# A change to a kernel

A Trainium2 kernel in raw Bass. Each change is traced through the code before it is run; then its result is given, and at the end why.

## The inputs

From the reference program:

~~~python
kernel_name = 'mk_decoder_preln_d1_seqx_r8_90b70a'
~~~

The reference program's inputs, by name, type and shape:

~~~text
x: float32 [8, 56, 128]
ctx_1024: float32 [8, 1500, 128]
L0_attn_W_kv: float32 [128, 32]
L0_attn_g_kv: float32 [32]
L0_attn_W_kdec: float32 [32, 128]
L0_attn_W_vdec: float32 [32, 128]
L0_attn_W_q: float32 [128, 64]
L0_attn_W_qdec: float32 [64, 128]
L0_attn_W_krope: float32 [128, 512]
L0_attn_W_qrope: float32 [64, 512]
L0_attn_W_o: float32 [128, 128]
L0_xattn_projection: float32 [32, 128]
L0_ffn_W_router: float32 [128, 8]
L0_ffn_W_up: float32 [8, 128, 512]
L0_ffn_W_down: float32 [8, 512, 128]
L0_ffn_W_sh_up: float32 [128, 512]
L0_ffn_W_sh_down: float32 [512, 128]
~~~

## The kernel

This version passes the check below. Parts that the changes do not touch are left out, as marked.

~~~python
from contextlib import ExitStack
import concourse.bass as bass
from concourse import mybir
import numpy as np
F32 = mybir.dt.float32
F32R = mybir.dt.float32r
U32 = mybir.dt.uint32
ALU = mybir.AluOpType
ACT = mybir.ActivationFunctionType
AX_X = mybir.AxisListType.X
B, T, D = 8, 56, 128
H, HD, RD = 16, 8, 32
KVR, QR = 32, 64
L, M = 1500, 32
E, HID = 8, 512
LN_EPS, RMS_EPS, XN_EPS, TOPK_EPS = 1e-5, 1e-6, 1e-6, 1e-6
SLOT = 64
PAIRS = B // 2
QK = HD + RD
HP = H // 2
VW = HD + 1
NT = B * T
GR = 4
CT = -(-L // 128)
GL = CT * 32
CW = D + 2
RING = 3
WRING = 3
CHUNKS = HID // 128
NCH = (E + 1) * CHUNKS
PIECE = 6
NPC = NCH // PIECE
PPP = 2 * NPC // PAIRS
AHEAD = 3
TAIL = 2
FIRST = CHUNKS - TAIL
NSP = NCH - TAIL
DONE = (B - 2) * T
LATE = 2
LATE_AT = (13, 20)
LOW_AT = (5, 19, 24)
SQUARED = (0, 1, 6, 7)
OUT_AT = (5, 12, 13, 17, 21, 25, 29, 33)
ADD_AT = (13, 15, 18, 22, 26, 30, 34)
WARM = 2
WARM_YT = 1
WARM_Y3, WARM_GATE = 5, 2
NEG = -3.0e38
W128 = dict(xpad=PAIRS * 128, ident=128, wkv=KVR, wq=QR, proj=M, krope=H * RD, wo=D, router=E, mask=T, cos=RD, sin=RD, iota=E)
COL = {}
for _k, _n in W128.items():
    COL[_k] = (sum(v for v in list(W128.values())[:len(COL)]), _n)
N_X = W128["xpad"]
N_A = N_X + sum(W128[k] for k in ("ident", "wkv", "wq", "proj"))
N_W = sum(W128.values())
def decoder_layer(nc, pack128, wqcat, pack32, ctx_nat, ctx_tr, w_up, w_down, share, out):
    with ExitStack() as stack:
        def sb(name, shape, dt=F32):
            return stack.enter_context(nc.sbuf_tensor(name, shape, dt))
        def sem(name):
            return stack.enter_context(nc.semaphore(name))
        pk = sb("pk", [128, N_W])
# ... lines 63 to 81 left out
        kvrs = sb("kvrs", [128, PAIRS])
# ... lines 83 to 85 left out
        qtok = sb("qtok", [128, H, SLOT])
        ktok = sb("ktok", [128, H, SLOT])
        qT = sb("qT", [128, HP, 128])
        kT = sb("kT", [128, HP, 128])
# ... lines 90 to 92 left out
        pT = sb("pT", [128, HP, 128])
        rs = sb("rs", [128, H])
        at = sb("at", [128, H, HD])
        atT = sb("atT", [128, 128])
        x1 = sb("x1", [128, PAIRS, 128])
        y2 = sb("y2", [128, 128])
        y2T = sb("y2T", [128, 128])
# ... lines 100 to 115 left out
        gate, sel = (late[:, PAIRS * 128 + a * PAIRS * E:PAIRS * 128 + b * PAIRS * E].rearrange("p (k q e) -> p k q e", k=b - a, q=PAIRS)
                     for a, b in ((0, 3), (3, 8)))
        wkey = late[:, 0:H * QK].rearrange("p (h d) -> p h d", h=H)
        wkvg = late[0:KVR, H * QK:H * QK + 128]
        RA = stack.enter_context(nc.psum_tensor("RA", [128, 2, 512], F32))
        RB = stack.enter_context(nc.psum_tensor("RB", [128, 2, 512], F32))
        M0 = stack.enter_context(nc.psum_tensor("M0", [128, 512], F32))
        X0 = stack.enter_context(nc.psum_tensor("X0", [128, 512], F32))
        C0 = stack.enter_context(nc.psum_tensor("C0", [128, 512], F32))
        K0 = stack.enter_context(nc.psum_tensor("K0", [128, 512], F32))
        cb = craw[:, 0:E * NT].rearrange("p (e t) -> p e t", e=E)
        hf = craw[:, E * NT:(E + 4) * NT].rearrange("p (k t) -> p k t", k=4)
        rl = [a[:, :, :].rearrange("p h d -> p (h d)")[:, 0:NT] for a in rt]
        ot = qT[:, :, :].rearrange("p j t -> p (j t)")[:, 0:2 * NT].rearrange("p (k t) -> p k t", k=2)
        cT = kT[0:E, 0:4, :]
        acc = kT[:, 4:8, :].rearrange("p q (i t) -> p (q i) t", i=2)
        accv = acc[:, :, 0:T]
        he = craw[:, (E + 4) * NT:(E + 4) * NT + TAIL * B * SLOT].rearrange("p (k b t) -> p k b t", k=TAIL, b=B)
        fin = y1
        wde = qtok[:, :, :].rearrange("p h d -> p (h d)")[:, 0:TAIL * 128].rearrange("p (k d) -> p k d", k=TAIL)
        rt0q = [rt[0], sm[:, :, :, :].rearrange("p o j t -> p (o j t)")[:, 0:H * RD].rearrange("p (h d) -> p h d", h=H)]
        kvt, kvsq, kvn = (x1[:, k, :].rearrange("p (q d) -> p q d", q=PAIRS) for k in range(3))
        ctxn = craw[:, RING * GR * GL:].rearrange("p (r d) -> p r d", r=RING)
        ctxtv = craw[:, 0:RING * GR * GL].rearrange("p (r g t) -> p r g t", r=RING, g=GR)
        ubank = [RA[:, 0, :], RA[:, 1, :], RB[:, 0, :], RB[:, 1, :], M0[:, :]]
        UB = len(ubank)
        obank = [C0[:, :], K0[:, :], X0[:, :]]
        lbank = [C0[:, :], K0[:, :]]
        def source(c):
            return c if c < FIRST else c + TAIL if c < NSP else c - NSP + FIRST
        def expert(c):
            return 0 if c < FIRST else 1 + (c - FIRST) // CHUNKS
        def opens(c):
            return c == 0 or (c >= FIRST and (c - FIRST) % CHUNKS == 0)
        def closes(c):
            return c == FIRST - 1 or (c >= FIRST and (c - FIRST) % CHUNKS == CHUNKS - 1)
        def loads(k):
            return k // WRING + 1 + (k >= NPC and k % WRING == NPC % WRING)
        def on_pool(c):
            return c % 8 in (1, 5, 7) and c < NSP - 1
        def in_bank(c):
            return AHEAD <= c < NSP and not on_pool(c)
        def full(c, t):
            return ubank[c % UB][:, t] if in_bank(c) else hf[:, c % 4, t]
        def nth(c):
            return c + AHEAD
        def piece(n):
            return n if n < AHEAD else n - AHEAD
        def span(n):
            return slice(0, DONE) if n < AHEAD else slice(DONE, NT) if piece(n) < AHEAD else slice(0, NT)
        def low_count(n):
            return sum(on_pool(piece(k)) == on_pool(piece(n)) for k in range(n + 1))
        def wait_low(engine, n):
            engine.wait_ge(S["hlp"] if on_pool(piece(n)) else S["hlv"], low_count(n))
        def products(n):
            return n + 1 - sum(k in SQUARED for k in range(n + 1))
        def wait_full(engine, n):
            if n in SQUARED:
                engine.wait_ge(S["sq"], SQUARED.index(n) + 1)
            else:
                engine.wait_ge(S["h"], products(n))
        def pieces(k):
            j = k % NPC
            return slice(j * PIECE, min((j + 1) * PIECE, NCH if k < NPC else NSP))
        def raw(k):
            at_k = pieces(k)
            return wraw[:, k % WRING, 0:at_k.stop - at_k.start, :]
        def tiles(b):
            return ctxn[:, b % RING, :].rearrange("p (j d) -> p j d", j=CT)
        def col(name):
            a, n = COL[name]
            return pk[:, a:a + n]
        ident = col("ident")
        xin = col("xpad").rearrange("p (q d) -> p q d", q=PAIRS)
        s_x, s_inA, s_inB, s_inC, s_out = sem("s_x"), sem("s_inA"), sem("s_inB"), sem("s_inC"), sem("s_out")
        s_share, s_wde = sem("s_share"), sem("s_wde")
        s_cb = [sem("s_cb0"), sem("s_cb1")]
        s_cn = [sem(f"s_cn{i}") for i in range(RING)]
        s_ct = [sem(f"s_ct{i}") for i in range(RING)]
        s_w = [sem(f"s_w{i}") for i in range(WRING)]
        names = """pads ones qcT qcp qTv ln_stat ln_mean ln_eps ln_pow y1 yT qc kvtok kvcp kvsq kvss kvms kvpow kvn kvtp kvnT v vv
            wkt wkg wab wkey pq kr pk rq rc rk qadd kadd qtp ktp qT kT sc idm smx sub prb ptp pT pv rsum atn atp atT wo x1 y2 y2tp y2T
            pj rfqp rfq xo den drec x2 y3 y3tp y3T y3l cs rf rft ck kvs wh wl lg en one prbs topv topx topf dsum drc selc cmb
            cmtp cT up rl h sq hh hlv hlp dn ot acc0 accp dl fin fin2""".split()
        S = {n: sem("s_" + n) for n in names}
        block = stack.enter_context(nc.Block())
        @block.sync
        def _(sp):
            sp.dma_start(pk[:, 0:N_X], pack128[:, 0:N_X]).then_inc(s_x, 16)
            sp.dma_start(pk[:, N_X:N_A], pack128[:, N_X:N_A]).then_inc(s_inA, 16)
            sp.dma_start(pk[:, N_A:N_W], pack128[:, N_A:N_W]).then_inc(s_inB, 16)
            for g in range(2):
                sp.dma_start(wqc[g * QR:(g + 1) * QR, :], wqcat[:, g * 8 * QK:(g + 1) * 8 * QK]).then_inc(s_inC, 16)
            sp.dma_start(p32[:, :], pack32).then_inc(s_inC, 16)
            def context_t(b):
                if b >= RING:
                    sp.wait_ge(S["cs"], b - RING + 1)
                sp.dma_start(ctxtv[:, b % RING, :, :], ctx_tr[b]).then_inc(s_ct[b % RING], 16)
            def context_n(b):
                if b >= RING:
                    sp.wait_ge(S["ck"], b - RING + 1)
                sp.dma_start(ctxn[:, b % RING, :], ctx_nat[b]).then_inc(s_cn[b % RING], 16)
            def weights(k):
                if k >= WRING:
                    sp.wait_ge(S["wl"], k - WRING + 1)
                a, b = pieces(k).start, pieces(k).stop
                if k < NPC:
                    sp.dma_start(raw(k), w_up[:, a:b, :]).then_inc(s_w[k % WRING], 16)
                    return
                if k == NPC:
                    sp.dma_start(raw(k)[:, 0:FIRST, :], w_down[:, 0:FIRST, :]).then_inc(s_w[k % WRING], 16)
                    a = FIRST
                sp.dma_start(raw(k)[:, a - pieces(k).start:, :], w_down[:, a + TAIL:b + TAIL, :]).then_inc(s_w[k % WRING], 16)
# ... lines 229 to 264 left out
        def _(pe):
            def slots(a, b):
                return a[:, b // 2, (b % 2) * SLOT:(b % 2) * SLOT + SLOT]
            def ctx_scores(b):
                pe.wait_ge(s_ct[b % RING], 16 * (b // RING + 1))
                if b >= 1:
                    pe.wait_ge(S["rf"], b)
                for g in range(GR):
                    mm = pe.matmul(C0[M * g:M * (g + 1), 0:GL], col("proj"), ctxtv[:, b % RING, g, :], start=True, stop=True)
                mm.then_inc(S["cs"], 1)
            def ctx_sums(b):
                pe.wait_ge(S["rft"], b + 1)
                pe.wait_ge(s_cn[b % RING], 16 * (b // RING + 1))
                if b >= 1:
                    pe.wait_ge(S["kvs"], b)
                for j in range(CT):
                    g = j % GR
                    mm = pe.matmul(K0[M * g:M * (g + 1), 0:D + 1], rft[:, b % 2, j, :], tiles(b)[:, j, 0:D + 1],
                                   start=(j < GR), stop=(j >= CT - GR))
                mm.then_inc(S["ck"], 1)
            def keep_warm(n, bank=K0):
                for _ in range(n):
                    pe.matmul(bank[:, 0:128], ident, ident, start=True, stop=True)
            def queries(p):
                if p >= 1:
                    pe.wait_ge(S["sub"], 2 * p)
                for g in range(2):
                    mm = pe.matmul(RA[:, g, 0:8 * QK], qcT[g * QR:(g + 1) * QR, p, :], wqc[g * QR:(g + 1) * QR, :], start=True, stop=True)
                mm.then_inc(S["pq"], 1)
            def key_heads(g):
                return RB[:, g, 0:8 * QK].rearrange("p (h d) -> p h d", h=8)
            def queries_turned(p):
                if p == 0:
                    pe.wait_ge(S["pads"], 2)
                pe.wait_ge(S["qadd"], p + 1)
                pe.wait_ge(S["rq"], 3 * (p + 1))
                for j in range(HP):
                    mm = pe.transpose(RA[:, j // 4, (j % 4) * 128:(j % 4 + 1) * 128],
                                      qtok[:, 2 * j:2 * j + 2, :].rearrange("p h d -> p (h d)"), ident)
                mm.then_inc(S["qtp"], 1)
            def all_keys(p):
                pe.wait_ge(S["wkey"], 2)
                pe.wait_ge(S["kT"], 2 * p)
                for g in range(2):
                    mm = pe.matmul(RB[:, g, 0:8 * QK], yT[:, p, :], wkey[:, 8 * g:8 * g + 8, :].rearrange("p h d -> p (h d)"),
                                   start=True, stop=True)
                mm.then_inc(S["kr"], 1)
            def rope_keys(p):
                for g in range(2):
                    mm = pe.matmul(key_heads(g)[:, :, HD:QK], yT[:, p, :], col("krope")[:, g * 256:(g + 1) * 256], start=True, stop=True)
                mm.then_inc(S["kr"], 1)
            def content_keys(p):
                for g in range(2):
                    mm = pe.matmul(key_heads(g)[:, :, 0:HD], kvnT[:, p, :], p32[:, g * 64:(g + 1) * 64], start=True, stop=True)
                mm.then_inc(S["pk"], 1)
            def keys_turned(p):
                if p == 0:
                    pe.wait_ge(S["rk"], 3)
                else:
                    pe.wait_ge(S["pT"], 2 * p)
                for j in range(HP):
                    if j % (HP // 2) == 0:
                        pe.wait_ge(S["kadd"], 2 * p + 1 + j // (HP // 2))
                    mm = pe.transpose(RB[:, j // 4, (j % 4) * 128:(j % 4 + 1) * 128],
                                      ktok[:, 2 * j:2 * j + 2, :].rearrange("p h d -> p (h d)"), ident)
                    if j % (HP // 2) == HP // 2 - 1:
                        mm.then_inc(S["ktp"], 1)
            def masked_scores(p):
                if p >= 1:
                    pe.wait_ge(S["qT"], p + 1)
                else:
                    pe.wait_ge(S["qTv"], 1)
                    pe.wait_ge(S["idm"], 2)
                for o in range(2):
                    if p == 0 and o == 1:
                        pe.wait_ge(S["qT"], 1)
                    r = slice(64 * o, 64 * o + SLOT)
                    pe.matmul(RA[:, o, 0:HP * T], identr[r, :], maskr[r, :].unsqueeze(1).broadcast_to([SLOT, HP, T]),
                              start=True, stop=False)
                for j in range(HP):
                    if j % (HP // 2) == 0:
                        pe.wait_ge(S["kT"], 2 * p + 1 + j // (HP // 2))
                    for i in range(2):
                        for o in range(2):
                            r = slice(64 * o, 64 * o + SLOT)
                            mm = pe.matmul(RA[i * SLOT:(i + 1) * SLOT, o, j * T:(j + 1) * T],
                                           qT[r, j, i * SLOT:(i + 1) * SLOT], kT[r, j, i * SLOT:i * SLOT + T],
                                           start=False, stop=(j == HP - 1))
                            if j == HP - 1 and i == 1:
                                mm.then_inc(S["sc"], 1)
            def probabilities_turned(p):
                pe.wait_ge(S["prb"], 2 * (p + 1))
                if p < PAIRS - 1:
                    pe.wait_ge(S["rk"], 3 * (p + 2))
                for j in range(HP):
                    mm = pe.transpose(RB[:, j // 4, (j % 4) * 128:(j % 4 + 1) * 128],
                                      pr[:, j, :, :].rearrange("p o t -> p (o t)"), ident)
                    if j % (HP // 2) == HP // 2 - 1:
                        mm.then_inc(S["ptp"], 1)
            def attend(p):
                if p == 0:
                    pe.wait_ge(S["vv"], 1)
                else:
                    pe.wait_ge(S["x1"], p)
                for j in range(HP):
                    if j % (HP // 2) == 0:
                        pe.wait_ge(S["pT"], 2 * p + 1 + j // (HP // 2))
                    for i in range(2):
                        mm = pe.matmul(M0[i * SLOT:(i + 1) * SLOT, j * 2 * VW:(j + 1) * 2 * VW],
                                       pT[:, j, i * SLOT:(i + 1) * SLOT], vv[:, 2 * p + i, j, :], start=True, stop=True)
                mm.then_inc(S["pv"], 1)
            def heads_turned(p):
                pe.wait_ge(S["atn"], p + 1)
                pe.transpose(M0[:, 144:272], at[:, :, :].rearrange("p h d -> p (h d)"), ident).then_inc(S["atp"], 1)
            def attn_out(p):
                pe.wait_ge(S["atT"], p + 1)
                pe.matmul(M0[:, 272:400], atT[:, :], col("wo"), start=True, stop=True).then_inc(S["wo"], 1)
            def y2_transpose(p):
                pe.wait_ge(S["y2"], p + 1)
                if p >= 1:
                    pe.wait_ge(S["y3T"], 2 * p)
                pe.transpose(X0[:, 0:128], y2[:, :], ident).then_inc(S["y2tp"], 1)
            def query_features(p):
                pe.wait_ge(S["y2T"], p + 1)
                pe.wait_ge(S["pj"], 2)
                pe.matmul(X0[:, 128:256], proj4[:, :, :].rearrange("p g m -> p (g m)"), y2T[:, :], start=True, stop=True).then_inc(S["rfqp"], 1)
            def cross_out(p):
                pe.wait_ge(S["rfq"], p + 1)
                pe.wait_ge(S["kvs"], 2 * p + 2)
                for i in range(2):
                    mm = pe.matmul(X0[i * SLOT:(i + 1) * SLOT, 256:256 + D + 1], rfq[:, i * SLOT:(i + 1) * SLOT],
                                   kvs[:, 2 * p + i, :], start=True, stop=True)
                mm.then_inc(S["xo"], 1)
            def y3_transpose(p):
                pe.wait_ge(S["y3"], p + 1)
                pe.transpose(X0[:, 0:128], y3[:, :], ident).then_inc(S["y3tp"], 1)
# ... lines 401 to 404 left out
            def y1_transpose(p):
                pe.wait_ge(S["y1"], p + 1)
                return pe.transpose(M0[:, p * 128:(p + 1) * 128], y1[:, p, :], ident)
            def latents_turned(p):
                return pe.transpose(X0[0:KVR, p * 128:(p + 1) * 128], kvn[:, p, :], ident)
            def query_latents(p0, p1):
                return pe.matmul(X0[:, p0 * 128:p1 * 128], wq2[:, :, :].rearrange("p g r -> p (g r)"),
                                 yT[:, p0:p1, :].rearrange("p q t -> p (q t)"), start=True, stop=True)
            def values():
                wv = p32[:, H * HD:2 * H * HD].rearrange("p (j o d) -> p j o d", j=HP, o=2)
                for b in range(B):
                    for o in range(2):
                        mm = pe.matmul(M0[64 * o:64 * o + 64, b * 64:(b + 1) * 64], slots(kvnT, b), wv[:, :, o, :],
                                       start=True, stop=True)
                mm.then_inc(S["v"], 1)
# ... lines 420 to 427 left out
            query_latents(0, 1).then_inc(S["qcp"], 1)
            pe.transpose(K0[0:KVR, 128:256], col("wkv"), ident).then_inc(S["wkt"], 1)
            pe.wait_ge(s_inC, 48)
            pe.wait_ge(S["qcT"], 1)
            queries(0)
            pe.wait_ge(S["wkg"], 1)
            pe.matmul(K0[:, 256:384], wkvg, p32[:, 0:H * HD], start=True, stop=True).then_inc(S["wab"], 1)
            pe.wait_ge(S["kvn"], 1)
            latents_turned(0).then_inc(S["kvtp"], 1)
# ... lines 437 to 439 left out
            pe.wait_ge(S["kvnT"], 1)
            pe.wait_ge(S["rk"], 2)
            content_keys(0)
            pe.wait_ge(S["qc"], 2)
# ... lines 444 to 502 left out
            def product_high(bank, wh, wl, xh, first):
                pe.matmul(bank, wh, xh, start=first, stop=False)
                pe.matmul(bank, wl, xh, start=False, stop=False)
            def product_low(bank, wh, xl, last):
                return pe.matmul(bank, wh, xl, start=False, stop=last)
            def tokens(a, b0, b1):
                return a.rearrange("p q (i t) -> p (q i) t", i=2)[:, b0:b1, 0:T]
            def up_high(c, b0, b1):
                w = source(c)
                if c == 0 or w // PIECE != source(c - 1) // PIECE:
                    pe.wait_ge(S["wl"], w // PIECE + 1)
                product_high(ubank[c % UB][:, b0 * T:b1 * T], wuh[:, w, :], wul[:, w, :], tokens(y3h[:, :, :], b0, b1), True)
            def up_low(c, b0, b1):
                return product_low(ubank[c % UB][:, b0 * T:b1 * T], wuh[:, source(c), :], tokens(y3l[:, :, :], b0, b1), True)
            def up(c):
                if c >= UB:
                    if in_bank(c - UB):
                        wait_low(pe, nth(c - UB))
                    elif nth(c - UB) in SQUARED:
                        pe.wait_ge(S["rl"], nth(c - UB) + 1)
                    else:
                        pe.wait_ge(S["h"], products(nth(c - UB)))
                up_high(c, 0, B)
                up_low(c, 0, B).then_inc(S["up"], 1)
            def router(p):
                return pe.matmul(M0[:, p * E:(p + 1) * E], y3T[:, p, :], col("router"), start=True, stop=True)
            def down_high(n):
                c, t, e = piece(n), span(n), expert(piece(n))
                if opens(c) and e == 2:
                    pe.wait_ge(S["cT"], 1)
                elif opens(c) and e >= 3:
                    pe.wait_ge(S["acc0"], 1) if e == 3 else pe.wait_ge(S["ot"], e - 3)
                if c % PIECE == 0:
                    pe.wait_ge(S["wl"], NPC + c // PIECE + 1)
                pe.wait_ge(S["hh"], n + 1)
                first = opens(c) and (n < AHEAD or c >= AHEAD)
                product_high(obank[e % 3][:, t], wdh[:, c, :], wdl[:, c, :], hh[:, c % 4, t], first)
            def down_low(n):
                c, t = piece(n), span(n)
                wait_low(pe, n)
                mm = product_low(obank[expert(c) % 3][:, t], wdh[:, c, :], hl[:, c % 4, t], closes(c) and n >= AHEAD)
                if n >= AHEAD:
                    mm.then_inc(S["dn"], 1)
            def down(n):
                down_high(n)
                down_low(n)
            p, done = PAIRS - 1, B - 2
            pe.wait_ge(S["y3T"], 2 * p)
            for c in range(4):
                up_high(c, 0, done)
            pe.wait_ge(S["x1"], PAIRS)
            for q in range(p):
                router(q)
# ... lines 556 to 582 left out
            def down_last(c):
                k = c - NSP
                if k == 0:
                    pe.wait_ge(S["ot"], E - 1)
                    pe.matmul(lbank[1][:, 256:512], ident, x2[:, 2:4, :].rearrange("p q d -> p (q d)"), start=True, stop=False)
                    pe.wait_ge(s_wde, 16)
                pe.wait_ge(S["h"], products(nth(c)))
                for p in (2, 3, 0, 1):
                    pe.matmul(lbank[p // 2][:, p * 128:(p + 1) * 128], he[:, k, 2 * p:2 * p + 2, :].rearrange("p b t -> p (b t)"),
                              wde[:, k, :], start=(k == 0 and p == 0), stop=False)
            def sums_turned():
                pe.wait_ge(S["accp"], E)
                for p in (2, 3, 0, 1):
                    mm = pe.matmul(lbank[p // 2][:, p * 128:(p + 1) * 128], acc[:, 2 * p:2 * p + 2, :].rearrange("p b t -> p (b t)"), ident,
                                   start=False, stop=(p % 2 == 1))
                    if p == 3:
                        mm.then_inc(S["dl"], 1)
                mm.then_inc(S["dn"], 1)
            for c in range(NCH):
                down(nth(c)) if c < NSP else down_last(c)
                if c + UB < NCH:
                    up(c + UB)
# ... lines 605 to 610 left out
        @block.scalar
        def _(act):
            def copy(dst, src, after, n, done, scale=1.0):
                act.wait_ge(S[after], n)
                act.activation(dst, src, ACT.Copy, scale=scale).then_inc(S[done], 1)
            def flat(a):
                return a.rearrange("p a b -> p (a b)")
            def ctx_exp(b):
                act.wait_ge(S["cs"], b + 1)
                if b >= 1:
                    act.wait_ge(S["rft"], b)
                act.activation(rf[:, :], C0[:, 0:GL], ACT.Exp,
                               scale=float(D) ** -0.5).then_inc(S["rf"], 1)
            def ctx_kv(b):
                copy(kvs[:, b, :], K0[:, 0:D + 1], "ck", b + 1, "kvs")
            def weights_high(k):
                act.wait_ge(s_w[k % WRING], 16 * loads(k))
                act.activation((wuh if k < NPC else wdh)[:, pieces(k), :], raw(k), ACT.Copy).then_inc(S["wh"], 1)
            def y3_copies(p):
                copy(y3T[:, p, :], X0[:, 0:128], "y3tp", p + 1, "y3T")
                copy(y3h[:, p, :], X0[:, 0:128], "y3tp", p + 1, "y3T")
            def query_exp(p):
                act.wait_ge(S["rfqp"], p + 1)
                if p >= 1:
                    act.wait_ge(S["xo"], p)
                act.activation(rfq[:, :], X0[:, 128:256], ACT.Exp, scale=float(D) ** -0.5).then_inc(S["rfq"], 1)
            copy(yT[:, 0, :], M0[:, 0:128], "yT", 1, "qc")
            copy(qcT[:, 0, :], X0[:, 0:128], "qcp", 1, "qcT")
            act.wait_ge(s_inC, 48)
            copy(wkvg, K0[0:KVR, 128:256], "wkt", 1, "wkg", scale=p32[:, 256:257])
            copy(kvnT[:, 0, :], X0[0:KVR, 0:128], "kvtp", 1, "kvnT", scale=p32[:, 256:257])
            copy(flat(yT[:, 1:PAIRS, :]), M0[:, 128:512], "yT", 2, "qc")
            act.wait_ge(s_inB, 16)
            act.activation(wkey[:, :, HD:QK], col("krope").rearrange("p (h d) -> p h d", h=H), ACT.Copy).then_inc(S["wkey"], 1)
            copy(wkey[:, :, 0:HD], K0[:, 256:384].rearrange("p (h d) -> p h d", h=H), "wab", 1, "wkey")
            def turned_queries(p):
                copy(flat(qT[:, :, :]), flat(RA[:, :, :]), "qtp", p + 1, "qT")
            def half(dst, g, after, p, done):
                copy(flat(dst[:, g * HP // 2:(g + 1) * HP // 2, :]), RB[:, g, :], after, 2 * p + g + 1, done)
            def probabilities(p, o):
                if o == 0:
                    act.wait_ge(S["pads"], 2)
                    if p >= 1:
                        act.wait_ge(S["ptp"], 2 * p)
                act.wait_ge(S["sub"], 2 * p + o + 1)
                act.activation(pr[:, :, o, 0:T], sm[:, o, :, :], ACT.Exp, scale=float(QK) ** -0.5).then_inc(S["prb"], 1)
            half(kT, 0, "ktp", 0, "kT")
            half(kT, 1, "ktp", 0, "kT")
            copy(flat(qT[:, HP // 2:HP, :]), RA[:, 1, :], "qtp", 1, "qT")
            copy(flat(qcT[:, 1:PAIRS, :]), X0[:, 128:512], "qcp", 2, "qcT")
            probabilities(0, 0)
            ctx_exp(0)
            copy(flat(kvnT[:, 1:PAIRS, :]), X0[0:KVR, 128:512], "kvtp", 2, "kvnT", scale=p32[:, 256:257])
            probabilities(0, 1)
            weights_high(0)
            act.wait_ge(S["v"], 1)
            act.wait_ge(S["ones"], 1)
            for o in range(2):
                src = M0[64 * o:64 * o + 64, :].rearrange("p (b j d) -> p b j d", b=B, j=HP)
                ins = act.activation(vv[64 * o:64 * o + 64, :, :, o * VW:o * VW + HD], src, ACT.Copy)
            ins.then_inc(S["vv"], 1)
            half(pT, 0, "ptp", 0, "pT")
            half(pT, 1, "ptp", 0, "pT")
            ctx_kv(0)
            ctx_exp(1)
            weights_high(1)
            for p in range(1, PAIRS):
                act.wait_ge(S["sc"], 2 * p)
                half(kT, 0, "ktp", p, "kT")
                half(kT, 1, "ktp", p, "kT")
                copy(atT[:, :], M0[:, 144:272], "atp", p, "atT")
                turned_queries(p)
                if p == 2:
                    y3_copies(p - 2)
                ctx_kv(2 * p - 1)
                if p < PAIRS - 1:
                    ctx_exp(2 * p)
                    weights_high(3 * p - 1)
                    weights_high(3 * p)
                    probabilities(p, 0)
                    copy(y2T[:, :], X0[:, 0:128], "y2tp", p, "y2T")
                    ctx_kv(2 * p)
                    ctx_exp(2 * p + 1)
                    probabilities(p, 1)
                    query_exp(p - 1)
                else:
                    y3_copies(p - 2)
                    ctx_exp(2 * p)
                    probabilities(p, 0)
                    copy(y2T[:, :], X0[:, 0:128], "y2tp", p, "y2T")
                    probabilities(p, 1)
                    ctx_exp(2 * p + 1)
                    query_exp(p - 1)
                act.wait_ge(S["pv"], p)
                half(pT, 0, "ptp", p, "pT")
                half(pT, 1, "ptp", p, "pT")
                if p == PAIRS - 1:
                    ctx_kv(2 * p)
                weights_high(3 * p + 1 if p < PAIRS - 1 else 3 * p - 1)
            def relu(n):
                c, t = piece(n), span(n)
                act.wait_ge(S["up"], n + 1)
                if n >= 2:
                    wait_full(act, n - 2)
                act.activation(rl[n % 2][:, t], ubank[c % UB][:, t], ACT.Relu).then_inc(S["rl"], 1)
            def square(n):
                c, t = piece(n), span(n)
                act.wait_ge(S["rl"], n + 1)
                if c >= 4 and not in_bank(c):
                    wait_low(act, nth(c - 4))
                act.activation(full(c, t), rl[n % 2][:, t], ACT.Square).then_inc(S["sq"], 1)
            def hidden_high(n):
                c, t = piece(n), span(n)
                wait_full(act, n)
                if c >= 4:
                    act.wait_ge(S["dn"], c - 3)
                act.activation(hh[:, c % 4, t], full(c, t), ACT.Copy).then_inc(S["hh"], 1)
            p = PAIRS - 1
            copy(atT[:, :], M0[:, 144:272], "atp", p + 1, "atT")
            y3_copies(p - 1)
            ctx_kv(B - 1)
            weights_high(2 * NPC - LATE - 1)
            copy(y2T[:, :], X0[:, 0:128], "y2tp", p + 1, "y2T")
            query_exp(p)
            relu(0)
# ... lines 736 to 745 left out
            act.activation(gate[:, 0, :, :], M0[:, 0:PAIRS * E].rearrange("p (q e) -> p q e", q=PAIRS), ACT.Exp,
                           scale=-1.0).then_inc(S["en"], 1)
            for c in range(1, NCH):
                relu(nth(c))
# ... lines 750 to 757 left out
            act.wait_ge(S["dl"], 1)
            act.activation(fin[:, 2:4, :], lbank[1][:, 256:512].rearrange("p (q d) -> p q d", q=2), ACT.Copy).then_inc(S["fin2"], 1)
            act.wait_ge(S["fin2"], 1)
            act.dma_start(out[:, 2:4, :], fin[:, 2:4, :]).then_inc(s_out, 16)
        @block.gpsimd
        def _(pool):
            pool.memset(mhalf[:, :], -0.5)
            pool.memset(vv[:, :, :, :], 0.0).then_inc(S["pads"], 1)
            pool.memset(qtok[:, :, QK:SLOT], 0.0)
            pool.memset(ktok[:, :, QK:SLOT], 0.0)
            pool.memset(pr[:, :, :, T:SLOT], 0.0).then_inc(S["pads"], 1)
            def power(dst, src, after, n, done):
                pool.wait_ge(S[after], n)
                pool.tensor_tensor(dst, src, mhalf[:, 0:src.shape[1]], ALU.pow).then_inc(S[done], 1)
            pool.wait_ge(S["pads"], 2)
            power(rstd[:, 0, 0:1], vpe[:, 0, 0:1], "ln_eps", 1, "ln_pow")
            pool.wait_ge(s_inA, 16)
            pool.tensor_copy(wq2[:, :, :], col("wq").unsqueeze(1).broadcast_to([128, 2, QR])).then_inc(S["pj"], 1)
            power(rstd[:, 0, 1:PAIRS], vpe[:, 0, 1:PAIRS], "ln_eps", 2, "ln_pow")
            def normalise(p):
                pool.tensor_scalar(y1[:, p, :], xin[:, p, :], mv[:, 0, p, 0:1], rstd[:, 0, p:p + 1],
                                   ALU.subtract, ALU.mult).then_inc(S["y1"], 1)
            pool.wait_ge(S["ln_pow"], 2)
            pool.wait_ge(S["y1"], 1)
            normalise(1)
            power(kvrs[:, 0:1], kvms[:, 0:1], "kvms", 1, "kvpow")
            normalise(2)
            normalise(3)
            pool.tensor_copy(proj4[:, :, :], col("proj").unsqueeze(1).broadcast_to([128, GR, M])).then_inc(S["pj"], 1)
            def key_sums(p):
                if p == 0:
                    pool.wait_ge(S["rk"], 2)
                else:
                    pool.wait_ge(S["rk"], 3 * p + 2)
                    pool.wait_ge(S["ktp"], 2 * p)
                for g in range(2):
                    heads_g = slice(g * H // 2, (g + 1) * H // 2)
                    pool.tensor_tensor(ktok[:, heads_g, HD:QK], rt[0][:, heads_g, :], rt[1][:, heads_g, :],
                                       ALU.add).then_inc(S["kadd"], 1)
            key_sums(0)
            power(kvrs[:, 1:PAIRS], kvms[:, 1:PAIRS], "kvms", 2, "kvpow")
            key_sums(1)
            def low(dst, src, high, done):
                pool.tensor_tensor(dst, src, high.bitcast(F32), ALU.subtract).then_inc(S[done], 1)
            def weights_low(k):
                pool.wait_ge(S["wh"], k + 1)
                h, l = (wuh, wul) if k < NPC else (wdh, wdl)
                low(l[:, pieces(k), :], raw(k), h[:, pieces(k), :], "wl")
            def ln_power(k, p):
                power(rstd[:, k, p:p + 1], vpe[:, k, p:p + 1], "ln_eps", 2 * p + k + 2, "ln_pow")
            weights_low(0)
            for p in range(1, PAIRS):
                weights_low(3 * p - 2)
                if p >= 2:
                    ln_power(2, p - 2)
# ... lines 813 to 819 left out
            def hidden_low(n):
                c, t = piece(n), span(n)
                if not on_pool(c):
                    return
                pool.wait_ge(S["hh"], n + 1)
                if c >= 4:
                    pool.wait_ge(S["dn"], c - 3)
                low(hl[:, c % 4, t], hf[:, c % 4, t], hh[:, c % 4, t], "hlp")
            ln_power(1, PAIRS - 1)
            pool.wait_ge(S["y2"], PAIRS)
            weights_low(2 * NPC - len(LOW_AT) - 1)
            ln_power(2, PAIRS - 1)
            pool.wait_ge(S["y3"], PAIRS)
            for n in range(AHEAD):
                hidden_low(n)
            def add_expert(e):
                pool.wait_ge(S["ot"], e)
                if e == 1:
                    pool.wait_ge(S["acc0"], 1)
                else:
                    pool.wait_ge(S["accp"], e - 1)
                pool.tensor_tensor(accv, accv, ot[:, e % 2, :].rearrange("p (b t) -> p b t", b=B),
                                   ALU.add).then_inc(S["accp"], 1)
            for c in range(NCH):
# ... lines 844 to 851 left out
        def _(v):
            count = {}
            def step(ins, name):
                ins.then_inc(S[name], 1)
                count[name] = count.get(name, 0) + 1
            def own(name):
                v.wait_ge(S[name], count[name])
            def bcast(a, shape):
                return a.unsqueeze(len(a.shape)).broadcast_to(shape)
            def high(dst, src):
                return v.tensor_copy(dst, src)
            def low(dst, src, h):
                return v.tensor_tensor(dst, src, h.bitcast(F32), ALU.subtract)
            def features_turned(b):
                v.wait_ge(S["rf"], b + 1)
                if b >= 2:
                    v.wait_ge(S["ck"], b - 1)
                step(v.transpose(rft[:, b % 2, :, :].rearrange("p j m -> p (j m)"), rf[:, :]), "rft")
            def y3_low(p):
                v.wait_ge(S["y3T"], 2 * p + 2)
                step(low(y3l[:, p, :], y3T[:, p, :], y3h[:, p, :]), "y3l")
            def ln_stats(x, k, p):
                step(v.bn_stats(stats[:, k, p, :], x), "ln_stat")
            def ln_mean(k, p):
                own("ln_stat")
                step(v.bn_aggr(mv[:, k, p, :], stats[:, k, p, :]), "ln_mean")
            def ln_eps(k, p0, p1):
                own("ln_mean")
                step(v.tensor_scalar(vpe[:, k, p0:p1], mv[:, k, p0:p1, 1], LN_EPS, None, ALU.add), "ln_eps")
            def ln_apply(dst, x, k, p):
                return v.tensor_scalar(dst, x, mv[:, k, p, 0:1], rstd[:, k, p:p + 1], ALU.subtract, ALU.mult)
            def latents_squared(src, p0, p1):
                t, q = kvt[:, p0:p1, :], kvsq[:, p0:p1, :]
                step(v.tensor_copy(t, src.rearrange("p (q d) -> p q d", d=KVR)), "kvcp")
                own("kvcp")
                step(v.tensor_tensor(q, t, t, ALU.mult), "kvsq")
                own("kvsq")
                step(v.tensor_reduce(kvss[:, p0:p1], q, AX_X, ALU.add), "kvss")
                own("kvss")
                step(v.tensor_scalar(kvms[:, p0:p1], kvss[:, p0:p1], 1.0 / KVR, RMS_EPS, ALU.mult, ALU.add), "kvms")
            def latents_normed(n, p0, p1):
                v.wait_ge(S["kvpow"], n)
                step(v.tensor_tensor(kvn[:, p0:p1, :], kvt[:, p0:p1, :], bcast(kvrs[:, p0:p1], [128, p1 - p0, KVR]), ALU.mult), "kvn")
            v.wait_ge(s_x, 16)
# ... lines 896 to 907 left out
            step(v.tensor_tensor(identr[:, :].rearrange("p (i q) -> p i q", i=2), halves[0], halves[1], ALU.add), "idm")
            v.wait_ge(S["kvtok"], 1)
            latents_squared(C0[:, 0:KVR], 0, 1)
            def heads(region):
                return region[:, :, 0:8 * QK].rearrange("p g (h d) -> p g h d", h=8)
            c4 = [128, 2, 8, RD]
            half = [128, 2, 8, RD // 2]
            def by_bank(a):
                return a[:, :, :].rearrange("p (g h) d -> p g h d", g=2)
            def table(name, a, b, shape):
                return col(name)[:, a:b].unsqueeze(1).unsqueeze(1).broadcast_to(shape)
            def times_cos(region, bufs=rt):
                v.tensor_tensor(by_bank(bufs[0]), heads(region)[:, :, :, HD:QK], table("cos", 0, RD, c4), ALU.mult)
            def times_sin(region, k, done, bufs=rt):
                a, b = (0, 16) if k == 0 else (16, 0)
                step(v.tensor_tensor(by_bank(bufs[1])[:, :, :, a:a + 16], heads(region)[:, :, :, HD + b:HD + b + 16],
                                     table("sin", a, a + 16, half), ALU.mult), done)
            def content(region, tok, done):
                th = tok[:, :, :].rearrange("p (g h) d -> p g h d", g=2)
                step(v.tensor_copy(th[:, :, :, 0:HD], heads(region)[:, :, :, 0:HD]), done)
            def key_content(p):
                th = ktok[:, :, :].rearrange("p (g h) d -> p g h d", g=2)
                step(v.tensor_scalar(th[:, :, :, 0:HD], heads(RB)[:, :, :, 0:HD], kvrs[:, p:p + 1], None, ALU.mult), "rk")
            def query_cos():
                own("rq")
                rope = heads(RA)[:, :, :, HD:QK]
                step(v.tensor_tensor(rope, rope, table("cos", 0, RD, c4), ALU.mult), "rc")
            def query_sum(bufs=rt):
                own("rq")
                own("rc")
                step(v.tensor_tensor(by_bank(qtok)[:, :, :, HD:QK], heads(RA)[:, :, :, HD:QK], by_bank(bufs[1]), ALU.add), "qadd")
            def attn_sums(p):
                v.wait_ge(S["pv"], p + 1)
                step(v.reciprocal(rs[:, :], M0[:, 0:HP * 2 * VW].rearrange("p (h d) -> p h d", h=H)[:, :, HD]), "rsum")
            def attn_norm(p):
                own("rsum")
                if p >= 1:
                    v.wait_ge(S["atp"], p)
                step(v.tensor_tensor(at[:, :, :], M0[:, 0:HP * 2 * VW].rearrange("p (h d) -> p h d", h=H)[:, :, 0:HD],
                                     bcast(rs[:, :], [128, H, HD]), ALU.mult), "atn")
            def residual1(p):
                v.wait_ge(S["wo"], p + 1)
                step(v.tensor_tensor(x1[:, p, :], M0[:, 272:400], xin[:, p, :], ALU.add), "x1")
            def stats1(p):
                own("x1")
                ln_stats(x1[:, p, :], 1, p)
            def norm2(p):
                v.wait_ge(S["ln_pow"], 2 * p + 3)
                if p >= 1:
                    v.wait_ge(S["y2tp"], p)
                step(ln_apply(y2[:, :], x1[:, p, :], 1, p), "y2")
            def cross_sums(p):
                v.wait_ge(S["xo"], p + 1)
                step(v.tensor_scalar(den[:, 0:1], X0[:, 256 + D:257 + D], XN_EPS * float(M) ** 0.5, None, ALU.add), "den")
            def cross_recip():
                own("den")
                step(v.reciprocal(den[:, 1:2], den[:, 0:1]), "drec")
            def residual2(p):
                own("drec")
                step(v.scalar_tensor_tensor(out=x2[:, p, :], in0=X0[:, 256:256 + D], scalar=den[:, 1:2], in1=x1[:, p, :],
                                            op0=ALU.mult, op1=ALU.add), "x2")
            def stats2(p):
                own("x2")
                ln_stats(x2[:, p, :], 2, p)
            def norm3(p):
                v.wait_ge(S["ln_pow"], 2 * p + 4)
                if p >= 1:
                    v.wait_ge(S["y3tp"], p)
                step(ln_apply(y3[:, :], x2[:, p, :], 2, p), "y3")
            def key_reads(p):
                times_cos(RB)
                times_sin(RB, 0, "rk")
                times_sin(RB, 1, "rk")
            def query_reads(bufs=rt):
                times_sin(RA, 0, "rq", bufs)
                times_sin(RA, 1, "rq", bufs)
                query_cos()
            def cross_residual(p):
                cross_sums(p)
                cross_recip()
                residual2(p)
                stats2(p)
                ln_mean(2, p)
                ln_eps(2, p, p + 1)
            def softmax_part(p, o):
                v.wait_ge(S["sc"], 2 * p + o + 1)
                scores = RA[:, o, 0:HP * T].rearrange("p (j t) -> p j t", j=HP)
                step(v.tensor_reduce(mx[:, o, :], scores, AX_X, ALU.max), "smx")
                own("smx")
                step(v.tensor_tensor(sm[:, o, :, :], scores, bcast(mx[:, o, :], [128, HP, T]), ALU.subtract), "sub")
            v.wait_ge(s_inB, 16)
            v.wait_ge(S["kr"], 1)
            key_reads(0)
            latents_normed(1, 0, 1)
            v.wait_ge(S["pq"], 1)
            query_reads(rt0q)
            v.wait_ge(S["pads"], 2)
            v.wait_ge(S["pk"], 1)
            content(RB, ktok, "rk")
            content(RA, qtok, "rq")
            query_sum(rt0q)
            step(high(maskr[:, :], col("mask")), "idm")
            v.memset(vv[0:64, :, :, HD:HD + 1], 1.0)
            v.memset(vv[64:128, :, :, VW + HD:VW + HD + 1], 1.0).then_inc(S["ones"], 1)
            v.wait_ge(S["kvtok"], 2)
            latents_squared(M0[:, KVR:PAIRS * KVR], 1, PAIRS)
            v.wait_ge(S["qtp"], 1)
            step(v.tensor_copy(qT[:, 0:HP // 2, :].rearrange("p j t -> p (j t)"), RA[:, 0, :]), "qTv")
            v.wait_ge(S["kadd"], 2)
            v.wait_ge(S["kr"], 2)
            key_reads(1)
            latents_normed(2, 1, PAIRS)
            softmax_part(0, 0)
            softmax_part(0, 1)
            features_turned(0)
            v.wait_ge(S["pq"], 2)
            v.wait_ge(S["kadd"], 4)
            times_sin(RA, 0, "rq")
            times_sin(RA, 1, "rq")
            v.wait_ge(S["ktp"], 2)
            key_content(1)
            query_cos()
            v.wait_ge(S["qtp"], 1)
            content(RA, qtok, "rq")
            query_sum()
            for p in range(1, PAIRS):
                more = p < PAIRS - 1
                features_turned(2 * p - 1)
                attn_sums(p - 1)
                attn_norm(p - 1)
                if p >= 2:
                    cross_residual(p - 2)
                    norm3(p - 2)
                if more:
                    own("qadd")
                    v.wait_ge(S["kr"], p + 2)
                    times_cos(RB)
                residual1(p - 1)
                stats1(p - 1)
                if more:
                    times_sin(RB, 0, "rk")
                ln_mean(1, p - 1)
                ln_eps(1, p - 1, p)
                if more:
                    times_sin(RB, 1, "rk")
                    v.wait_ge(S["ktp"], 2 * (p + 1))
                    key_content(p + 1)
                if more:
                    features_turned(2 * p)
                norm2(p - 1)
                v.wait_ge(S["prb"], 2 * p)
                softmax_part(p, 0)
                softmax_part(p, 1)
                if more:
                    v.wait_ge(S["pq"], p + 2)
                    v.wait_ge(S["kadd"], 2 * (p + 2))
                    query_reads()
                    v.wait_ge(S["qtp"], p + 1)
                    content(RA, qtok, "rq")
                    query_sum()
                else:
                    features_turned(2 * p)
                    features_turned(2 * p + 1)
                    cross_residual(p - 1)
                if p >= 2:
                    y3_low(p - 2)
            def tok(a):
                return a.rearrange("p (b t) -> p b t", b=B)
            def hidden(n):
                c, t = piece(n), span(n)
                if n in SQUARED:
                    return
                v.wait_ge(S["rl"], n + 1)
                if c >= NSP:
                    step(v.scalar_tensor_tensor(out=he[:, c - NSP, :, 0:T], in0=tok(ubank[c % UB][:, t]), scalar=0.0,
                                                in1=tok(rl[n % 2][:, t]), op0=ALU.max, op1=ALU.mult), "h")
                    return
                if c >= 4 and not in_bank(c):
                    v.wait_ge(S["hh"], nth(c - 4) + 1)
                    wait_low(v, nth(c - 4))
                step(v.scalar_tensor_tensor(out=full(c, t), in0=ubank[c % UB][:, t], scalar=0.0, in1=rl[n % 2][:, t],
                                            op0=ALU.max, op1=ALU.mult), "h")
            def hidden_low(n):
                c, t = piece(n), span(n)
                if on_pool(c):
                    return
                v.wait_ge(S["hh"], n + 1)
                if c >= 4:
                    v.wait_ge(S["dn"], c - 3)
                step(low(hl[:, c % 4, t], full(c, t), hh[:, c % 4, t]), "hlv")
# ... lines 1098 to 1114 left out
            def expert_out(e):
                v.wait_ge(S["dn"], FIRST + CHUNKS * e)
                if e == 0:
                    step(v.tensor_copy(accv, tok(obank[0][:, 0:NT])), "acc0")
                    return
                v.wait_ge(s_cb[e > 2], 16 * (2 if e <= 2 else E - 2))
                if e >= 3:
                    v.wait_ge(S["accp"], e - 2)
                step(v.tensor_tensor(ot[:, e % 2, :], obank[e % 3][:, 0:NT], cb[:, e - 1, :], ALU.mult), "ot")
            shape = [128, PAIRS, E]
            def choose_probs():
                v.memset(acc[:, :, T:SLOT], 0.0)
                v.memset(he[:, :, :, T:SLOT], 0.0)
                v.wait_ge(S["en"], 1)
                step(v.tensor_scalar(gate[:, 1, :, :], gate[:, 0, :, :], 1.0, None, ALU.add), "one")
                own("one")
                step(v.reciprocal(gate[:, 2, :, :], gate[:, 1, :, :]), "prbs")
            def choose_top():
                own("prbs")
                for p in range(PAIRS):
                    step(v.max(top[:, p, :], gate[:, 2, p, :]), "topv")
                own("topv")
                for p in range(PAIRS):
                    step(v.max_index(topi[:, p, :], top[:, p, :], gate[:, 2, p, :]), "topx")
            def choose_share():
                own("topx")
                step(v.tensor_copy(topf[:, :, :], topi[:, :, 0:2]), "topf")
                step(v.tensor_tensor(tden[:, 0, :], top[:, :, 0], top[:, :, 1], ALU.add), "dsum")
                own("dsum")
                step(v.tensor_scalar(tden[:, 1, :], tden[:, 0, :], TOPK_EPS, None, ALU.add), "dsum")
                own("dsum")
                step(v.reciprocal(tden[:, 2, :], tden[:, 1, :]), "drc")
                own("topf")
                iota = col("iota").unsqueeze(1).broadcast_to(shape)
                for k in range(2):
                    step(v.tensor_tensor(sel[:, k, :, :], iota, bcast(topf[:, :, k], shape), ALU.is_equal), "selc")
            def choose_weights():
                own("selc")
                for k in range(2):
                    step(v.tensor_tensor(sel[:, 2 + k, :, :], sel[:, k, :, :], bcast(top[:, :, k], shape), ALU.mult), "selc")
                own("selc")
                step(v.tensor_tensor(sel[:, 0, :, :], sel[:, 2, :, :], sel[:, 3, :, :], ALU.add), "selc")
                own("selc")
                own("drc")
                step(v.tensor_tensor(sel[:, 4, :, :], sel[:, 0, :, :], bcast(tden[:, 2, :], shape), ALU.mult), "cmb")
# ... lines 1160 to 1170 left out
def _constants():
# ... lines 1172 to 1178 left out
    return {
        "ident": np.eye(128, dtype=np.float32), "mask": mask.reshape(128, T), "cos": cos.reshape(128, RD),
        "sin": sin.reshape(128, RD), "iota": np.tile(np.arange(E, dtype=np.float32), (128, 1)),
    }
def kernel(x, ctx_1024, L0_attn_W_kv, L0_attn_g_kv, L0_attn_W_kdec, L0_attn_W_vdec, L0_attn_W_q, L0_attn_W_qdec,
# ... lines 1184 to 1211 left out
    args = [nc.dram_tensor(k, v.shape, mybir.dt.from_np(v.dtype), kind="ExternalInput").ap() for k, v in arrays.items()]
    out = nc.dram_tensor("out", (128, PAIRS, D), F32, kind="ExternalOutput").ap()
    share = nc.dram_tensor("share", (E, B, T), F32, kind="Internal").ap()
# ... lines 1215 to 1218 left out
~~~

## The check

Each version is built for the chip and then run in the instruction-level simulator with its race detector on. The run must end, and the outputs must be finite and agree with the reference within bounds. A version can fail by a data race, a semaphore race, a deadlock, NaN or inf, wrong values, a read of memory that it has not written, or a refusal by the build. The simulator fills memory that was never written with NaN and refuses most reads of bytes that still belong to an earlier tile. The race detector takes semaphore waits and drains, with what follows from them, as order. Queue order serves between TensorE's matmuls and transposes, except in the row-tile case below; on another engine it does not order a compute instruction's write after an earlier compute instruction's read, whatever the distance. It also counts as data races, when nothing orders them, two engines on one PSUM bank and 32-partition quadrant, reads included; two matmuls from different row tiles of one tiling mode into one bank and quadrant; and two Pool instructions in which different Q7 cores both read or both write the same 16 partitions, the cores being counted from each operand's start partition. A wait on an engine's compute instruction covers its earlier compute instructions. Most reads of SBUF or PSUM bytes last written under another tensor's name are refused, padding included.

## Change 1, to the kernel above

~~~diff
--- before.py
+++ after.py
@@ -194,7 +194,7 @@
         s_ct = [sem(f"s_ct{i}") for i in range(RING)]
         s_w = [sem(f"s_w{i}") for i in range(WRING)]
         names = """pads ones qcT qcp qTv ln_stat ln_mean ln_eps ln_pow y1 yT qc kvtok kvcp kvsq kvss kvms kvpow kvn kvtp kvnT v vv
-            wkt wkg wab wkey pq kr pk rq rc rk qadd kadd qtp ktp qT kT sc idm smx sub prb ptp pT pv rsum atn atp atT wo x1 y2 y2tp y2T
+            wkt wkg wab wkey pq kr pk rq rc rk kcon qcon qadd kadd qtp ktp qT kT sc idm smx sub prb ptp pT pv rsum atn atp atT wo x1 y2 y2tp y2T
             pj rfqp rfq xo den drec x2 y3 y3tp y3T y3l cs rf rft ck kvs wh wl lg en one prbs topv topx topf dsum drc selc cmb
             cmtp cT up rl h sq hh hlv hlp dn ot acc0 accp dl fin fin2""".split()
         S = {n: sem("s_" + n) for n in names}
@@ -297,7 +297,11 @@
                 if p == 0:
                     pe.wait_ge(S["pads"], 2)
                 pe.wait_ge(S["qadd"], p + 1)
-                pe.wait_ge(S["rq"], 3 * (p + 1))
+                if p < 2:
+                    pe.wait_ge(S["rq"], 3 * (p + 1))
+                else:
+                    pe.wait_ge(S["rq"], 2 * p + 4)
+                    pe.wait_ge(S["qcon"], p - 1)
                 for j in range(HP):
                     mm = pe.transpose(RA[:, j // 4, (j % 4) * 128:(j % 4 + 1) * 128],
                                       qtok[:, 2 * j:2 * j + 2, :].rearrange("p h d -> p (h d)"), ident)
@@ -354,8 +358,11 @@
                                 mm.then_inc(S["sc"], 1)
             def probabilities_turned(p):
                 pe.wait_ge(S["prb"], 2 * (p + 1))
-                if p < PAIRS - 1:
-                    pe.wait_ge(S["rk"], 3 * (p + 2))
+                if p == 0:
+                    pe.wait_ge(S["rk"], 6)
+                elif p < PAIRS - 1:
+                    pe.wait_ge(S["rk"], 2 * p + 6)
+                    pe.wait_ge(S["kcon"], p)
                 for j in range(HP):
                     mm = pe.transpose(RB[:, j // 4, (j % 4) * 128:(j % 4 + 1) * 128],
                                       pr[:, j, :, :].rearrange("p o t -> p (o t)"), ident)
@@ -629,6 +636,18 @@
             def y3_copies(p):
                 copy(y3T[:, p, :], X0[:, 0:128], "y3tp", p + 1, "y3T")
                 copy(y3h[:, p, :], X0[:, 0:128], "y3tp", p + 1, "y3T")
+            def by_head(region):
+                return region[:, :, 0:8 * QK].rearrange("p g (h d) -> p g h d", g=2, h=8)[:, :, :, 0:HD]
+            def key_content(p):
+                act.wait_ge(S["kvpow"], 2)
+                act.wait_ge(S["kr"], p + 1)
+                act.wait_ge(S["ktp"], 2 * p)
+                act.activation(ktok[:, :, 0:HD].rearrange("p (g h) d -> p g h d", g=2), by_head(RB), ACT.Copy,
+                               scale=kvrs[:, p:p + 1]).then_inc(S["kcon"], 1)
+            def query_content(p):
+                act.wait_ge(S["pq"], p + 1)
+                act.wait_ge(S["qtp"], p)
+                act.activation(qtok[:, :, 0:HD].rearrange("p (g h) d -> p g h d", g=2), by_head(RA), ACT.Copy).then_inc(S["qcon"], 1)
             def query_exp(p):
                 act.wait_ge(S["rfqp"], p + 1)
                 if p >= 1:
@@ -682,6 +701,8 @@
                 turned_queries(p)
                 if p == 2:
                     y3_copies(p - 2)
+                if p < PAIRS - 1:
+                    key_content(p + 1)
                 ctx_kv(2 * p - 1)
                 if p < PAIRS - 1:
                     ctx_exp(2 * p)
@@ -693,6 +714,7 @@
                     ctx_exp(2 * p + 1)
                     probabilities(p, 1)
                     query_exp(p - 1)
+                    query_content(p + 1)
                 else:
                     y3_copies(p - 2)
                     ctx_exp(2 * p)
@@ -788,7 +810,7 @@
                 if p == 0:
                     pool.wait_ge(S["rk"], 2)
                 else:
-                    pool.wait_ge(S["rk"], 3 * p + 2)
+                    pool.wait_ge(S["rk"], 5 if p == 1 else 2 * p + 4)
                     pool.wait_ge(S["ktp"], 2 * p)
                 for g in range(2):
                     heads_g = slice(g * H // 2, (g + 1) * H // 2)
@@ -1050,8 +1072,6 @@
                 ln_eps(1, p - 1, p)
                 if more:
                     times_sin(RB, 1, "rk")
-                    v.wait_ge(S["ktp"], 2 * (p + 1))
-                    key_content(p + 1)
                 if more:
                     features_turned(2 * p)
                 norm2(p - 1)
@@ -1063,7 +1083,6 @@
                     v.wait_ge(S["kadd"], 2 * (p + 2))
                     query_reads()
                     v.wait_ge(S["qtp"], p + 1)
-                    content(RA, qtok, "rq")
                     query_sum()
                 else:
                     features_turned(2 * p)
~~~

### Trace

1. The hunks in order.
 - Names: adds semaphores `kcon` and `qcon`.
 - `queries_turned`: for p >= 2 the wait becomes `rq` at 2p+4 plus `qcon` at p-1. It guards RA and `qtok`.
 - `probabilities_turned`: waits `rk` 6 for p=0, else `rk` 2p+6 plus `kcon` p. It guards RB.
 - ACT gains `by_head`, `key_content`, `query_content`. They read RB or RA (both banks, all four quadrants) and write content columns of `ktok` or `qtok`; the key one takes scale `kvrs`.
 - ACT loop: `key_content(p + 1)` before `ctx_kv(2 * p - 1)`, and `query_content(p + 1)` after `query_exp(p - 1)`, for p = 1, 2.
 - Pool `key_sums`: wait is `rk` 5 for p=1, else 2p+4.
 - DVE loop: removes the `ktp` wait with `key_content(p + 1)`, and removes `content(RA, qtok, "rq")`.

2. Do the new counts match the producers? `rk` on DVE: `key_reads(0)` gives 2, `content(RB, ktok, "rk")` gives 3, `key_reads(1)` gives 5, the prologue's `key_content(1)` gives 6. In the loop only two `times_sin(RB, ...)` steps remain per trip: 8 after p=1, 10 after p=2. `key_sums(2)` waits 8, `key_sums(3)` waits 10; `probabilities_turned(1)` waits 8 and (2) waits 10. These agree. `rq`: 3 for slot 0, 6 after slot 1, then 8 and 10; `queries_turned(2)` waits 8 and (3) waits 10. Both `own("rq")` calls use the DVE's own running count. Counts are consistent.

3. Do `kcon` and `qcon` reach their values? `kcon` is 1 after `key_content(2)` and 2 after `key_content(3)`; the waits are p=1: 1 and p=2: 2. `qcon` is 1 for slot 2 and 2 for slot 3; the waits are p-1 = 1 and 2. Each name has one producer, ACT, in its queue order. No foreign increment can meet these waits.

4. Are the new operands legal? ACT reads PSUM and writes SBUF in F32, and the patterns have the shape [128, 2, 8, 8] on both sides, since `(g h)` splits 16 heads and `0:8*QK` is 320 columns of each bank. `scale=kvrs[:, p:p + 1]` is a `[128,1]` operand, which the Trainium skill's ScalarE page allows. `kvrs[:, 1:PAIRS]` is written by Pool `power(..., "kvms", 2, "kvpow")`, and ACT waits `kvpow` 2. Nothing here blocks the build.

5. Is the `ktok` data protected? The old tile must have been transposed before overwrite: `act.wait_ge(S["ktp"], 2 * p)` with argument 2 needs 4, both halves of `keys_turned(1)`. The next reader, `keys_turned(2)`, waits `pT` 4. Those come from ACT copies that wait `ptp` 3 and 4, given by `probabilities_turned(1)`, which waits `kcon` 1. So content precedes the transpose. For `qtok`, `query_content(2)` waits `qtp` 2 and `queries_turned(2)` waits `qcon` 1. SBUF order holds.

6. Waits that went with the removed blocks. The DVE loses `ktp` 2(p+1). Its next RB read, `times_cos(RB)` of the next trip, has its own `kr` wait, and its writes to `rt` follow `kadd` 2(p+2), kept before `query_reads`. The kept `qtp` wait still protects `query_sum`. Nothing on the DVE depended on the lost wait alone.

7. Do ACT and DVE now meet in RB? Previously DVE alone read the key products. Trip p=1:
 - PE `all_keys(2)` writes RB and increments `kr` to 3.
 - DVE: `v.wait_ge(S["kr"], p + 2)`, that is 3, then `times_cos(RB)`, later `times_sin(RB, 0, "rk")` and `times_sin(RB, 1, "rk")`, each reading RB columns HD:QK of all heads in both banks.
 - ACT: `key_content(2)` waits `kvpow` 2, `kr` 3, `ktp` 4, then reads RB columns 0:HD of the same heads, banks and partitions.
 The columns are disjoint, but the banks and quadrants are identical. The PSUM page of the Trainium skill says ScalarE-read with VectorE-read collides there even at disjoint columns of the bank, and the check counts reads included.

8. Is there an order between them by another path? ACT after DVE: would ACT wait on something DVE does after `times_cos`? `kvpow` and `ktp` 4 precede it; `kr` 3 comes from PE after `kT` 4, which is ACT's own. Preceding ACT waits in that trip are `sc` 2, `ktp`, `atp` 1 and `qtp` 2. `atp` 1 rests on `atn` 1, issued by DVE before `times_cos(RB)`. `qtp` 2 rests on `qadd` 2, from the prologue. None rests on `rk` 7 or 8.
 DVE after ACT: the DVE waits on other engines before the RB reads are `rf` 2, `pv` 1, `kr` 3, and `wo` 1 before the two sines. `wo` 1 rests on `atT` 1, which ACT issues before `key_content(2)`; the later `kcon` is waited on only by PE. So no path runs either way. An unseen PE order (lines 444 to 502 are left out) could put more waits on PE before `all_keys(2)`, but ACT and DVE are both released by that same `kr` 3, and no PE wait on `kcon` or on `rk` 8 can come before it: `kcon` 1 itself needs `kr` 3, and the waits on `rk` 8 sit in `probabilities_turned(1)` and Pool's `key_sums(2)`. The suspicion stands: an unordered bank conflict.

9. Does RA repeat it? Trip p=1: `queries(2)` gives `pq` 3. DVE waits `pq` 3 and runs two sines on RA, then `query_cos`, which reads and writes RA in place. ACT `query_content(2)` waits `pq` 3 and `qtp` 2 and reads RA. Preceding ACT work, `query_exp(0)` on `rfqp` 1, descends from `y2`, before the softmax on DVE. `qcon` is waited on only by PE in `queries_turned`. A DVE write meets an ACT read in one bank with no order. A second conflict of the same kind, repeated with slot 3 in trip p=2.

10. Could the moved waits hang first? `key_content(2)` puts a `kr` 3 wait in ACT ahead of `ctx_kv(1)` and `ctx_exp(2)`. Whether PE needs one of those before `all_keys(2)` lies in the omitted lines, so this cannot be settled. `query_content(2)` needs `queries(2)`, which waits `sub` 4; `sub` 4 follows `sc` 4 and `prb` 2, already produced. No cycle is visible.

11. Weighing: counts, data flow and legality hold, while the RB conflict of step 8 exists on every schedule, because both engines are released by the same semaphore and no wait separates them. The RA conflict comes later. A hang is possible only through unseen lines. The forecast is a data race, first in RB between ACT `key_content(2)` and DVE `times_cos` or `times_sin`.

Verdict before the run: it fails with a data race (chance of passing: 4 in 100).

### Result

The version failed with a data race.

~~~text
PsumBankConflict: PSUM bank conflict (core 0): Activation READ(RB) and the earlier DVE READ(RB) both use PSUM bank 2, partitions 0-31, and nothing orders them: the earlier instruction is DVE instruction #53 and engine Activation is only synchronized with DVE instructions through #52.
Prior Instruction I-1879 : DVE TensorTensor wait:S[s_kr]>=3 out=[dt.float32@rt0_set:[[512, 128], [1, 512]]] in=[dt.float32@RB_set+8:[[1024, 128], [512, 2], [40, 8], [1, 32]], dt.float32@pk_set+1472:[[1544, 128], [0, 2], [0, 8], [1, 32]]] op=AluOpType.mult 
Current Instruction I-1250 : ACT Activation wait:S[s_ktp]>=4 out=[dt.float32@ktok_set:[[1024, 128], [64, 16], [1, 8]]] in=[dt.float32@RB_set:[[1024, 128], [512, 2], [40, 8], [1, 8]], 0, dt.float32@kvrs_set+2:[[4, 128], [1, 1]], 0] func=ActivationFunctionType.Copy  update:S[s_kcon]++1
~~~

## Trying a fix

Step 7 found this conflict and step 8 the missing order: ACT I-1250, `key_content(2)` after `ktp` 4, and DVE #53, `times_cos(RB)` after `kr` 3, read RB's bank 2. DVE waits on `kcon` supply the order; step 9's RA pair needs `qcon`.

~~~diff
--- before.py
+++ after.py
@@ -1064,4 +1064,5 @@
                     own("qadd")
                     v.wait_ge(S["kr"], p + 2)
+                    v.wait_ge(S["kcon"], p)
                     times_cos(RB)
                 residual1(p - 1)
@@ -1081,4 +1082,5 @@
                 if more:
                     v.wait_ge(S["pq"], p + 2)
+                    v.wait_ge(S["qcon"], p)
                     v.wait_ge(S["kadd"], 2 * (p + 2))
                     query_reads()
~~~

In trips 1 and 2, `kcon` and `qcon` reach 1 and 2, so every DVE access to the key and query products follows ACT's copy. ACT's visible waits before those copies need no DVE work behind the new waits; PE's `queries_turned` already needs `qcon`. The remaining risk is a cycle through PE's left-out order, likely around `queries(2)`, which ACT now awaits before copying `pT`. A pass is likely. Chance of passing: 83 in 100.

The patched version passed the check.

The run bears out that ACT's copies and DVE's RB and RA accesses are now ordered, and no deadlock appeared; it was not run on a chip. The patch cures the fault and keeps both copies on ACT. It gives up the overlap of those copies with DVE's rope work and with what follows the new waits in DVE's queue, such as `residual1`. The `qcon` line was not tested alone, so the RA conflict stays unproven by a run. The cycle feared through left-out PE lines did not occur. The sentence on ACT's visible waits is too wide: ahead of `query_content(2)`, ACT waits for `sub` 3, which DVE issues behind its wait for `kcon` 1. What holds is that no visible ACT wait before a copy needs DVE work behind the wait which that same copy satisfies.

## Why change 1 failed

The deciding rule is the check's: two engines on one PSUM bank and 32-partition quadrant need an order, reads included. In the original kernel DVE made all these reads itself, so they were not accesses by two engines and the rule did not apply to them.

A chip could give wrong data too, if the two reads overlap: the PSUM page reports ScalarE-read with VectorE-read raising `PSUM_COLLISION`, disjoint columns included, with wrong data for colliding readers.

The trace in hindsight. The forecast was right, and steps 7 and 8 decided it; the message confirms both. Two details are loose: in step 7 each sine reads only one 16-column half of `HD:QK`, and step 1's "else" leaves out that `probabilities_turned(3)` waits for neither `rk` nor `kcon`. Step 9's RA conflict was not seen in a run of its own: the first run stopped at RB, and the patched version orders both. Step 10 rested on left-out lines. The patched version settles its doubt: it leaves `key_content` and `query_content` where the change put them, with their waits for `kr` and `pq`, and its run ended.

To carry over. When a PSUM access moves to another engine, list the accesses to the same bank and quadrant that other engines make and look for an order between them by semaphore waits or drains. Disjoint columns, or a shared wait on the producer, give no order.
